# A change to a kernel

A Trainium2 kernel in raw Bass. Each change is traced through the code before it is run; then its result is given, and at the end why.

## The inputs

From the reference program:

~~~python
kernel_name = 'mk_seq_postln_d1_jaxref_r4_a4c088'
~~~

The reference program's inputs, by name, type and shape:

~~~text
L0_attn_hidden_states: float32 [2, 2048, 256]
L0_attn_w_qkv: float32 [1024, 256]
L0_attn_w_gated: float32 [512, 256]
L0_attn_w_proj: float32 [256, 512]
L0_attn_decay: float32 [8]
L0_ffn_w_gate: float32 [704, 256]
L0_ffn_w_up: float32 [704, 256]
L0_ffn_w_down: float32 [256, 704]
~~~

## The kernel

This version passes the check below. Parts that the changes do not touch are left out, as marked.

~~~python
from contextlib import ExitStack
import numpy as np
import concourse.bass as bass
from concourse import mybir
from concourse.alu_op_type import AluOpType as ALU
F32 = mybir.dt.float32
BF16 = mybir.dt.bfloat16
F32R = mybir.dt.float32r
U32 = mybir.dt.uint32
I32 = mybir.dt.int32
ACT = mybir.ActivationFunctionType
AX = mybir.AxisListType
P = 128
BATCH, SEQ, DM = 2, 2048, 256
QK, VD, HEADS = 256, 512, 8
DQ, DV = QK // HEADS, VD // HEADS
FF = 704
BLOCK = 16
KC = DM // P
CHUNKS = SEQ // P
TILES = BATCH * CHUNKS
PAIRS = QK // 2
GROUPS = 2
PER = HEADS // GROUPS
WIN = 2 * QK + 2 * VD
BANK = 512
GU = 2 * FF
GU_TILES = GU // P
VC = VD // P
# ... lines 30 to 42 left out
ROOT_K = 0.703952253 / ROOT_A
ROOT_C = 0.703952253 * 2.38924456 / ROOT_A
ROOT_1 = -(10.0 / 3.0) / ROOT_A ** 2
ROOT_2 = 5.0 / ROOT_A ** 4
POW_STEPS = 2 + P.bit_length() - 1
POW_PITCH = 264
LOOP_FROM, LOOP_TO = 4, TILES // 2 - 1
PIECES = LOOP_TO - LOOP_FROM
W4 = GU_TILES * DM + KC * FF
PIECE = W4 // PIECES
assert PIECE * PIECES == W4 and PIECE % BLOCK == 0
NORMS = HEADS + 1
ZEROED = 4
WARM = 5
LAG = 3
NORM_STEPS = 8
# ... lines 59 to 64 stand in the diff
            return ctx.enter_context(nc.sbuf_tensor(name, shape, dt))
        def psum(name, shape):
            return ctx.enter_context(nc.psum_tensor(name, shape, F32))
# ... lines 68 to 80 stand in the diff
        w4 = sb("w4", [P, W4])
        wgu_hi = sb("wgu_hi", [P, KC, GU], F32R)
        wgu_lo = sb("wgu_lo", [P, KC, GU], F32R)
        powers = sb("powers", [HEADS + 1, POW_PITCH])
        dcol = sb("dcol", [HEADS, 1])
        dq = sb("dq", [P, GROUPS, P])
        shared = sb("shared", [P, 7 * HEADS * P])
        def views(buffer, *shapes):
            parts, at = [], 0
            for shape in shapes:
                size = int(np.prod(shape))
                axes = "abc"[:len(shape)]
                dims = dict(zip(axes, shape))
                flat = buffer[:, at:at + size]
                parts.append(flat if len(shape) == 1 else flat.rearrange(f"p ({' '.join(axes)}) -> p {' '.join(axes)}", **dims))
# ... lines 96 to 102 stand in the diff
        xt = sb("xt", [P, 2, DM])
        tab = sb("tab", [P, 2, 2, PAIRS])
        qk_cos = sb("qk_cos", [P, 2, 2, PAIRS])
        qkT = sb("qkT", [P, 2 * GROUPS, P])
        qdT = sb("qdT", [P, GROUPS, P])
        kd = sb("kd", [P, QK])
        state = sb("state", [P, 2, GROUPS, DV])
        v_mean = sb("v_mean", [P, KC * HEADS])
        stats = sb("stats", [P, 6])
        moments = sb("moments", [P, 2, 1 + NORMS])
        var, root, rsq, fine, poly, rstd = (sb(k, [P, 2, NORMS]) for k in ("var", "root", "rsq", "fine", "poly", "rstd"))
        shift = sb("shift", [P, 2, 1])
        squares = sb("squares", [P, VD])
        opened = sb("opened", [P, 2, VD])
        gatedT_hi = sb("gatedT_hi", [P, VC * P], F32R)
        gatedT_lo = sb("gatedT_lo", [P, VC * P], F32R)
        wproj_hi = sb("wproj_hi", [P, VC, DM], F32R)
        wproj_lo = sb("wproj_lo", [P, VC, DM], F32R)
        resid = sb("resid", [P, 2, DM])
        x1 = sb("x1", [P, TILES, DM])
        def quantiser(name, cols, bufs, **given):
            return {"amax": sb(name + "_amax", [P, cols // BLOCK]), "inv": sb(name + "_inv", [P, cols // BLOCK]),
                    "scale": sb(name + "_scale", [P, bufs, cols // BLOCK]),
# ... lines 126 to 129 left out
        x_fp4 = quantiser("x", 2 * DM, 1)
        x_steps = sb("x_steps", [P, TILES, DM], BF16)
        x_scales = sb("x_scales", [P, TILES, DM // BLOCK])
        to_state = 2 * (2 * QK + 3 * VD)
        silu, h, hq, resid2, y_out, _, h_unit, h_packed = views(
            shared, (FF,), (FF,), (2, FF), (2, DM), (2, DM), (to_state - 4 * FF - 4 * DM,), (2, FF), (2, FF))
        h_steps, h_size = (h_packed[:, k].bitcast(BF16).rearrange("p (b k) -> p b k", k=FF) for k in range(2))
        (hT_hi, wdown_hi), (hT_lo, wdown_lo) = (
            views(w[:].rearrange("p c n -> p (c n)"), (2, FC * P), (FC, DM)) for w in (win_hi, win_lo))
        h_fp4 = quantiser("h", FF, 2, unit=h_unit, rounder=h_size)
        h_shifted = sem("h_shifted")
        xq = sb("xq", [P, 2, DM])
# ... lines 142 to 146 left out
        ld_const, ld_proj, ld_w4, ld_decay = (sem(s) for s in ("ld_const", "ld_proj", "ld_w4", "ld_decay"))
        ld_win = [sem(f"ld_win{j}") for j in range(WIN // BANK)]
# ... lines 149 to 155 left out
        win_hi_ready, win_lo_ready = sem("win_hi_ready"), [sem(f"win_lo{j}_ready") for j in range(WIN // BANK)]
# ... lines 157 to 163 left out
        scores_done, ret_ready = sem("scores_done"), sem("ret_ready")
        qd_ready, kd_ready = sem("qd_ready"), sem("kd_ready")
        out_done, upd_done = sem("out_done"), sem("upd_done")
        state_summed, state_placed = sem("state_summed"), sem("state_placed")
        squared, opened_ready, heads_summed, resid_stats_done, resid_summed = (
            sem(s) for s in ("squared", "opened_ready", "heads_summed", "resid_stats_done", "resid_summed"))
# ... lines 170 to 173 left out
        resid_done, x1_ready = sem("resid_done"), sem("x1_ready")
# ... lines 175 to 178 left out
        h_done = [sem("h0_done"), sem("h1_done")]
        hT_done, hT_hi_ready, hT_lo_ready, z_done = sem("hT_done"), sem("hT_hi_ready"), sem("hT_lo_ready"), sem("z_done")
        resid2_done, stats2_done, pair_step = sem("resid2_done"), sem("stats2_done"), sem("pair_step")
        pair_ready, out_ready, xq_ready = sem("pair_ready"), sem("out_ready"), sem("xq_ready")
        pow_rows = bass.AP(tensor=pow_dram.tensor, offset=0, ap=[[POW_PITCH, HEADS + 1], [1, POW_PITCH]])
        flip = wgu_lo[:, 0, 0:(HEADS + 1) * P].bitcast(F32).rearrange("p (h t) -> p h t", t=P)
        xt_dram = x_tok.rearrange("b (c p) k -> c b p k", p=P)
        xf_dram = x_feat.rearrange("b (k p) (c t) -> c b p k t", p=P, t=P)
        tab_dram = tables.rearrange("(c p) f w j -> c p f w j", p=P)
        out_dram = out.rearrange("b (c p) k -> c b p k", p=P)
        w4_gu = w4[:, 0:GU_TILES * DM].rearrange("p (r k) -> p r k", k=DM)
        w4_down = w4[:, GU_TILES * DM:W4].rearrange("p (r k) -> p r k", k=FF)
        raw, wproj = views(x1[:].rearrange("p t k -> p (t k)"), (KC, WIN), (VC, DM))
        GU_COLS = [(BANK * j, min(BANK, GU - BANK * j)) for j in range(3)]
        G1 = FF - BANK
        U1 = BANK - G1
# ... lines 195 to 200 stand in the diff
        spread = lambda t: t.unsqueeze(2).to_broadcast([P, t.shape[1], BLOCK])
        def need(eng, s, value):
            if not (isinstance(value, int) and value <= 0):
                eng.wait_ge(s, value)
        def both_loops(eng, body, ffn_body, finish):
            first, last = 2 * LOOP_FROM, 2 * LOOP_TO
            for n in range(-2, first):
                body(n, n % 2, None)
            with eng.Fori(LOOP_FROM, LOOP_TO) as i:
                for b in range(2):
                    body(2 * i + b, b, i - LOOP_FROM)
            for n in range(last, TILES):
                body(n, n % 2, None)
            ffn_body(-2, 0)
            ffn_body(-1, 1)
            for n in range(first):
                finish(n)
                ffn_body(n, n % 2)
            finish(first)
            with eng.Fori(LOOP_FROM, LOOP_TO) as i:
                for b in range(2):
                    ffn_body(2 * i + b, b)
            for n in range(last, TILES + 5):
                ffn_body(n, n % 2)
        def valid(n):
            return not isinstance(n, int) or 0 <= n < TILES
        def in_turn(n):
# ... lines 228 to 237 stand in the diff
            return [t for t in (n - 5, n - 4) if valid(t)]
        def columns(t, n):
            if not isinstance(n, int):
                return t[:, bass.ds((n - 5) * (t.shape[1] // TILES), 2 * (t.shape[1] // TILES))]
            tiles = tiles_of(n)
            return t[:, tiles[0] * (t.shape[1] // TILES):(tiles[-1] + 1) * (t.shape[1] // TILES)]
        def width(n):
            return DM * len(tiles_of(n))
        def loads(n, b):
            return 16 * ((n - b) // 2 + 1) if isinstance(n, int) else 8 * (n - b) + 16
        block = ctx.enter_context(nc.Block())
        @block.sync
        def _(sp):
            def load_xf(c, b):
                n = 2 * c + b
                need(sp, x_hi_ready, n - 1)
                need(sp, x_lo_ready, n - 1)
                sp.dma_start(xf[:, b], xf_dram[c, b]).then_inc(ld_xf[b], 16)
            def load_xt(c, b):
                need(sp, resid_done, 2 * c + b - 1)
                sp.dma_start(xt[:, b], xt_dram[c, b]).then_inc(ld_xt[b], 16)
            def load_tab(c):
                need(sp, cos_done, 2 * c)
                need(sp, sin_done, 2 * c)
                sp.dma_start(tab[:], tab_dram[c]).then_inc(ld_tab, 16)
            sp.dma_start(dcol[:], decay.rearrange("(h a) -> h a", a=1)).then_inc(ld_decay, 16)
            load_xf(0, 0)
            load_xf(0, 1)
            load_tab(0)
            sp.dma_start(ident[:], eye).then_inc(ld_const, 16)
            sp.wait_ge(pow_step, POW_STEPS)
            sp.dma_start(pow_rows, powers[:]).then_inc(pow_saved, 16)
            sp.wait_ge(pow_saved, 16)
            sp.dma_start(flip, bass.AP(tensor=pow_dram.tensor, offset=1, ap=[[1, P], [POW_PITCH, HEADS + 1], [1, P]])).then_inc(ld_flip, 16)
            for j in range(PER):
                src = bass.AP(tensor=pow_dram.tensor, offset=j * POW_PITCH + P + 1,
                             ap=[[0, DQ], [PER * POW_PITCH, GROUPS], [1, P]])
# ... lines 275 to 281 stand in the diff
            def load_chunk(c):
                load_xf(c + 1, 0)
                load_xf(c + 1, 1)
                load_tab(c + 1)
                for b in range(2):
                    load_xt(c - 1, b)
            load_chunk(1)
            with sp.Fori(2, CHUNKS - 1) as c:
                load_chunk(c)
            for c in (CHUNKS - 2, CHUNKS - 1):
                for b in range(2):
                    load_xt(c, b)
            def store(c, b):
                sp.wait_ge(out_ready, 2 * c + b + 1)
                sp.dma_start(out_dram[c, b], y_out[:, b]).then_inc(stored[b], 16)
            with sp.Fori(0, CHUNKS) as c:
                for b in range(2):
                    store(c, b)
            for b in range(2):
                sp.wait_ge(stored[b], 16 * CHUNKS)
        @block.scalar
        def _(act):
            for j in (1, 0, 2):
                cols = slice(BANK * j, BANK * (j + 1))
                act.dma_start(raw[:, :, cols], w_in.rearrange("(c p) n -> p c n", p=P)[:, :, cols]).then_inc(ld_win[j], 16)
            def split_x(n, b):
                act.wait_ge(ld_xf[b], loads(n, b))
                need(act, g_done, n - 1)
                act.activation(x_hi[:, b], xf[:, b], ACT.Copy).then_inc(x_hi_ready, 1)
            def copy_gatedT(n):
                act.wait_ge(gated_turned, n + 1)
                need(act, y_done, n)
                act.activation(gatedT_hi[:], turn[:], ACT.Copy).then_inc(gatedT_ready, 1)
            def round_x_from(n):
                act.wait_ge(x_fp4["step"], FP4_STEPS // 2 * (n - 2))
                part = x_fp4["rounder"][:, 0, 0:width(n)]
                act.activation(part, part, ACT.Copy, bias=ROUNDER_FROM, scale=ROUNDER_BY).then_inc(x_fp4["rounder_ready"], 2)
            def round_w_from(piece):
                act.wait_ge(w_fp4["step"], FP4_STEPS * (piece + 1))
                part = w_fp4["rounder"][:, 0]
                act.activation(part, part, ACT.Copy, bias=ROUNDER_FROM, scale=ROUNDER_BY).then_inc(w_fp4["rounder_ready"], 1)
            def size_h(n, b):
                act.wait_ge(h_fp4["step"], H_STEPS * (n + 1))
                act.activation(h_size[:, b], h_unit[:, b], ACT.Abs, scale=SIZE_BY).then_inc(h_fp4["rounder_ready"], 1)
            def copy_qkT(n):
                act.wait_ge(turned, n + 1)
                need(act, scores_done, n)
                need(act, qd_ready, n)
                act.activation(qkT[:].rearrange("p c t -> p (c t)"), turn[:], ACT.Copy).then_inc(qkT_ready, 1)
            def copy_v(n, b):
                act.wait_ge(v_done, n + 1)
                need(act, out_done, n - 1)
                act.activation(vs[:, b], proj[:, 1], ACT.Copy).then_inc(v_copied, 1)
            def open_gate(n, b):
                act.wait_ge(g_done, n + 1)
                need(act, opened_ready, n - 1)
                act.activation(gate[:, b], proj[:, 2], ACT.Silu).then_inc(gate_ready, 1)
# ... lines 339 to 345 stand in the diff
                need(act, gated_turned, n - 1)
                for k in range(HEADS):
                    cols = slice(DV * k, DV * (k + 1))
                    last = act.activation(gated[:, b, cols], opened[:, b, cols], ACT.Copy, scale=rstd[:, b, 1 + k:2 + k])
                last.then_inc(gated_ready, 1)
            def norm_x1(n):
                act.wait_ge(joint_ready, n)
                for row, t in enumerate((n - 5, n - 4)):
                    if valid(t):
                        act.activation(x1[:, t], resid[:, 1 - row], ACT.Identity, bias=shift[:, row], scale=rstd[:, row, 0:1]).then_inc(x1_ready, 1)
            def place_state(n, b):
                act.wait_ge(state_summed, n + 1)
# ... lines 358 to 364 stand in the diff
                    copy_qkT(n)
                if valid(n):
                    open_gate(n, b)
                if valid(n + 2) and not (isinstance(n, int) and n < 0):
                    split_x(n + 2, b)
                if in_turn(n - LAG):
                    copy_gatedT(n - LAG)
                if piece is not None and b == 1:
                    round_w_from(piece)
                for group in weights(n, 0):
                    turn_weights(group)
                if carried(n - 1):
                    place_state(n - 1, 1 - b)
                if valid(n - 2):
                    normalise_heads(n - 2, b)
                if b == 1 and tiles_of(n - 1):
                    round_x_from(n - 1)
# ... lines 382 to 388 stand in the diff
                for group in weights(n, 1):
                    turn_weights(group)
                if b == 0 and tiles_of(n):
                    norm_x1(n)
                for group in weights(n, 2):
                    turn_weights(group)
            act.wait_ge(zeroed, ZEROED)
            act.activation(squares[:, 0:1], moments[:, 0, 0:1], ACT.Silu)
            split_x(0, 0)
            for j in range(WIN // BANK):
                cols = slice(BANK * j, BANK * (j + 1))
                act.wait_ge(ld_win[j], 16)
                if j == 1:
                    act.wait_ge(v_centred, 1)
                act.activation(win_hi[:, :, cols], raw[:, :, cols], ACT.Copy).then_inc(win_hi_ready, 1)
            split_x(1, 1)
            def turn_weights(group):
                act.wait_ge(w_turned, group + 1)
                if group < len(GU_GROUPS):
                    c, r, m = GU_GROUPS[group]
                    act.activation(wgu_hi[:, c, P * r:P * (r + m)], proj[:, group % 3, 0:P * m], ACT.Copy).then_inc(w_hi_ready, 1)
# ... lines 410 to 412 left out
                old = DM if c + 2 == FC else BANK
                act.activation(wdown_hi[:, c:c + 2].rearrange("p c n -> p (c n)")[:, 0:old], src[:, 0:old], ACT.Copy).then_inc(w_hi_ready, 1)
                if old < BANK:
                    act.activation(wdown_hi[F_OLD:P, c + 1], src[F_OLD:P, old:BANK], ACT.Copy).then_inc(w_hi_ready, 1)
            def split_xq(n, b):
# ... lines 418 to 420 left out
                act.activation(xq_hi[:, b].rearrange("p c t -> p (c t)"), turn[:, 0:DM], ACT.Copy).then_inc(xq_hi_ready, 1)
            def open_ffn(n, part):
                act.wait_ge(gu_done[part], n + 1)
                need(act, h_done[1], n)
                cols = (0, BANK) if part == 0 else (BANK, FF)
                act.activation(silu[:, cols[0]:cols[1]], proj[:, part, 0:cols[1] - cols[0]], ACT.Silu).then_inc(silu_done[part], 1)
            def split_h(n, b):
                act.wait_ge(hT_done, n + 1)
                need(act, z_done, n - 1)
                act.activation(hT_hi[:, b, 0:BANK], score[:, 0], ACT.Copy)
                act.activation(hT_hi[:, b, BANK:], score[:, 1, 0:FC * P - BANK], ACT.Copy).then_inc(hT_hi_ready, 1)
            def norm_out(n, b):
                act.wait_ge(pair_ready, n + 2 - b)
                need(act, stored[b], loads(n, b) - 16)
                act.activation(y_out[:, b], resid2_of(n, b), ACT.Identity, bias=pair["shift"][:, b:b + 1], scale=pair["rstd"][:, b:b + 1]).then_inc(out_ready, 1)
# ... lines 436 to 449 left out
            def finish(n):
                if n < LAG:
                    copy_gatedT(TILES - LAG + n)
# ... lines 453 to 466 left out
        def _(dve):
            dve.memset(state_bd[:], 0.0).then_inc(zeroed, 1)
            dve.memset(powers[:], 0.0).then_inc(zeroed, 1)
            dve.memset(state[:], 0.0).then_inc(zeroed, 1)
            dve.memset(moments[:], 1.0).then_inc(zeroed, 1)
            dve.memset(w_fp4["scale"][:], 0.0).then_inc(w_fp4["ready"], 1)
# ... lines 473 to 475 left out
            dve.tensor_copy(powers[0:HEADS, P + 1:P + 2], dcol[:]).then_inc(pow_step, 1)
# ... lines 477 to 490 left out
            def rotate_sum(n, b):
# ... lines 492 to 495 left out
                half = rot[:, b].rearrange("p (w h o e) -> p w h o e", w=2, h=HEADS, o=2)
                qk_sin = proj[:, 0].rearrange("p (w o j) -> p w o j", w=2, o=2)
                part = lambda t, o: t[:, :, o].rearrange("p w (h e) -> p w h e", h=HEADS)
                dve.tensor_tensor(half[:, :, :, 0], part(qk_cos, 0), part(qk_sin, 1), ALU.subtract)
                dve.tensor_tensor(half[:, :, :, 1], part(qk_cos, 1), part(qk_sin, 0), ALU.add).then_inc(rot_ready, 1)
            def decay_q(n):
                dve.wait_ge(qkT_ready, n + 1)
                if isinstance(n, int) and n == 0:
                    dve.wait_ge(ld_dq, 16 * PER)
                need(dve, out_done, n)
                dve.tensor_tensor(qdT[:].rearrange("p g t -> p (g t)"), turn[:, 0:GROUPS * P],
                                  dq[:].rearrange("p g t -> p (g t)"), ALU.mult).then_inc(qd_ready, 1)
            def decay_scores(n):
                dve.wait_ge(scores_done, n + 1)
                if isinstance(n, int) and n == 0:
                    dve.wait_ge(mask_ready, 1)
                need(dve, out_done, n)
                dve.tensor_tensor(ret[:].rearrange("p (j g) t -> p j (g t)", g=GROUPS), row_scores,
                                  dmask[:].rearrange("p (j g) t -> p j (g t)", g=GROUPS), ALU.mult).then_inc(ret_ready, 1)
            def add_resid(n, b):
# ... lines 516 to 522 stand in the diff
            def apply_gate(n, b):
# ... lines 524 to 530 stand in the diff
                dve.wait_ge(squared, n + 1)
                dve.tensor_reduce(moments[:, b, 2:2 + HEADS], head_cols(squares[:]), AX.X, ALU.add).then_inc(heads_summed, 1)
            def resid_moments(n, b):
                dve.bn_aggr(moments[:, b, 0:2], stats[:]).then_inc(resid_summed, 1)
            def last_moments(n, b):
                dve.wait_ge(resid_stats_done, n + 1)
                resid_moments(n, 1 - b)
            def sum_state(n, b):
                dve.wait_ge(upd_done, n + 1)
                need(dve, state_placed, n - 1)
                need(dve, state_summed, n)
                for g in range(GROUPS):
                    last = dve.scalar_tensor_tensor(state[:, b, g], state[:, b, g], dq[:, g, P - 1:P], upd[:, g], ALU.mult, ALU.add)
                last.then_inc(state_summed, 1)
            def joint_done(n):
                return NORM_STEPS // 2 * (n - 2)
            def columns_of(n, t):
                return t if valid(n - 2) else t[:, :, 0:1]
            def joint_var(n):
                if valid(n - 2):
                    dve.wait_ge(heads_summed, n)
                need(dve, resid_summed, n - 3 if not isinstance(n, int) else min(n - 3, TILES))
                dve.tensor_scalar(columns_of(n, var[:]), columns_of(n, moments[:, :, 1:1 + NORMS]), EPS, None, ALU.add).then_inc(joint_step, 1)
            def joint_guess(n):
                dve.wait_ge(joint_step, joint_done(n) + 1)
                dve.tensor_scalar(columns_of(n, root[:]).bitcast(I32), columns_of(n, var[:]).bitcast(I32), -0.5, float(ROOT_GUESS),
                                  ALU.mult, ALU.add).then_inc(joint_step, 1)
# ... lines 558 to 565 left out
            def joint_fine(n):
                dve.wait_ge(joint_step, joint_done(n) + 4)
                dve.scalar_tensor_tensor(columns_of(n, fine[:]), columns_of(n, rsq[:]), ROOT_C, columns_of(n, root[:]),
                                         ALU.add, ALU.mult).then_inc(joint_step, 1)
# ... lines 570 to 576 left out
            def joint_poly(n):
                dve.wait_ge(joint_step, joint_done(n) + 7)
                g = columns_of(n, rsq[:])
                dve.scalar_tensor_tensor(columns_of(n, poly[:]), g, ROOT_1, g, ALU.add, ALU.mult).then_inc(joint_step, 1)
            def joint_root(n):
                dve.wait_ge(joint_step, joint_done(n) + 8)
                need(dve, gated_ready, n - 2 if not isinstance(n, int) else min(n - 2, TILES))
                need(dve, x1_ready, n - 5)
                dve.scalar_tensor_tensor(columns_of(n, rstd[:]), columns_of(n, poly[:]), ROOT_2, columns_of(n, fine[:]),
                                         ALU.add, ALU.mult).then_inc(rstd_ready, 2)
# ... lines 587 to 589 left out
            def x_max(n):
                dve.wait_ge(x1_ready, n - 3 if not isinstance(n, int) else min(n - 3, TILES))
                at = slice(0, width(n) // BLOCK)
                dve.tensor_reduce(x_fp4["amax"][:, at], over_blocks(columns(x1_flat, n)), AX.X, ALU.max, apply_absolute_value=True).then_inc(
# ... lines 594 to 596 left out
            def x_scale(n):
                at = slice(0, width(n) // BLOCK)
                dve.wait_ge(x_fp4["step"], x_done(n) + 1)
                dve.tensor_scalar(columns(scales_flat, n), x_fp4["amax"][:, at], 1.0 / FP4_MAX, SCALE_MIN, ALU.mult, ALU.max)
                dve.tensor_scalar(x_fp4["inv"][:, at], x_fp4["amax"][:, at], TIE_DOWN / FP4_MAX, SCALE_MIN * TIE_DOWN,
                                  ALU.mult, ALU.max).then_inc(x_fp4["step"], 1)
            def x_inverse(n):
                at = slice(0, width(n) // BLOCK)
                dve.wait_ge(x_fp4["step"], x_done(n) + 2)
                dve.reciprocal(x_fp4["inv"][:, at], x_fp4["inv"][:, at]).then_inc(x_fp4["step"], 1)
# ... lines 607 to 619 left out
            def w_scale(piece):
                dve.wait_ge(w_fp4["ready"], piece + 1)
                dve.wait_ge(w_fp4["step"], FP4_STEPS * piece + 1)
                dve.tensor_scalar(w_fp4["scale"][:, 0], w_fp4["amax"][:], 1.0 / FP4_MAX, SCALE_MIN, ALU.mult, ALU.max)
# ... lines 624 to 637 left out
            def h_scale(n, b):
                need(dve, h_fp4["ready"], n - 1)
                dve.wait_ge(h_fp4["step"], H_STEPS * n + 1)
                dve.tensor_scalar(h_fp4["scale"][:, b], h_fp4["amax"][:], 1.0 / FP4_MAX, SCALE_MIN, ALU.mult, ALU.max)
# ... lines 642 to 646 left out
            def h_shift(n, b):
                dve.wait_ge(h_fp4["rounder_ready"], n + 1)
                dve.scalar_tensor_tensor(h_unit[:, b], h_size[:, b], SIZE_FROM, h_unit[:, b], ALU.max, ALU.add).then_inc(h_shifted, 1)
# ... lines 650 to 653 left out
            def body(n, b, piece):
# ... lines 655 to 678 left out
                if in_turn(n - LAG):
                    split_gated(n - LAG)
                for group in weights(n, 0):
                    turn_weights(group)
                if carried(n):
# ... lines 684 to 701 left out
                if in_turn(n - LAG):
                    add_resid(n - LAG, 1 - b)
                    resid_stats(n - LAG, 1 - b)
                if valid(n):
                    sum_squares(n, b)
                if in_turn(n - LAG):
                    resid_moments(n - LAG, b)
                if b == 0 and tiles_of(n):
                    x_max(n)
                if isinstance(n, int) and n == -1:
                    dve.wait_ge(mask_turned, 1)
                    dve.tensor_copy(dmask[:].rearrange("p (j g) t -> p g j t", g=GROUPS),
                                    score.rearrange("p g (j t) -> p g j t", t=P)).then_inc(mask_ready, 1)
                if isinstance(n, int) and n == 0:
                    dve.wait_ge(wproj_hi_ready, 1)
                    dve.tensor_tensor(wproj_lo[:], wproj, wproj_hi[:].bitcast(F32), ALU.subtract).then_inc(wproj_lo_ready, 1)
                if isinstance(n, int) and n == 2 * LOOP_FROM - 1:
# ... lines 719 to 721 left out
            v_cols = raw[:, :, BANK:BANK + VD].rearrange("p c (h v) -> p c h v", v=DV)
            per_head = v_mean[:].rearrange("p (c h) -> p c h", c=KC)
            def split_win(part, order):
                cols = slice(BANK * part, BANK * (part + 1))
# ... lines 726 to 728 left out
            dve.tensor_reduce(per_head, v_cols, AX.X, ALU.add).then_inc(v_mean_ready, 1)
            dve.wait_ge(v_mean_ready, 1)
            for c in range(KC):
                last = dve.scalar_tensor_tensor(v_cols[:, c], per_head[:, c].unsqueeze(2).to_broadcast([P, HEADS, DV]), -1.0 / DV,
                                                v_cols[:, c], ALU.mult, ALU.add)
# ... lines 734 to 736 left out
            def turn_weights(group):
                dve.wait_ge(w_hi_ready, group + 1 + (group == W_GROUPS - 1))
                if group < len(GU_GROUPS):
                    c, r, m = GU_GROUPS[group]
                    cols = slice(P * r, P * (r + m))
# ... lines 742 to 746 left out
                old = DM if c + 2 == FC else BANK
                flat = lambda t: t[:, c:c + 2].rearrange("p c n -> p (c n)")[:, 0:old]
                last = dve.tensor_tensor(flat(wdown_lo), src[:, 0:old], flat(wdown_hi).bitcast(F32), ALU.subtract)
                if old < BANK:
                    dve.tensor_tensor(wdown_lo[F_OLD:P, c + 1], src[F_OLD:P, old:BANK], wdown_hi[F_OLD:P, c + 1].bitcast(F32), ALU.subtract)
# ... lines 752 to 754 left out
            def split_h0(n, b):
                dve.wait_ge(hT_hi_ready, n + 1)
                need(dve, z_done, n - 1)
                dve.tensor_tensor(hT_lo[:, b, 0:BANK], score[:, 0], hT_hi[:, b, 0:BANK].bitcast(F32), ALU.subtract)
            def split_h1(n, b):
                dve.tensor_tensor(hT_lo[:, b, BANK:], score[:, 1, 0:FC * P - BANK], hT_hi[:, b, BANK:].bitcast(F32),
                                  ALU.subtract).then_inc(hT_lo_ready, 1)
            def add_out(n, b):
                dve.wait_ge(z_done, n + 1)
                if isinstance(n, int) and n == 0:
                    dve.wait_ge(x1_ready, TILES - LAG)
                if not (isinstance(n, int) and n >= TILES - 4):
                    need(dve, out_ready, n - 1)
                dve.tensor_tensor(resid2_of(n, b), z_of(b), x1[:, n], ALU.add).then_inc(resid2_done, 1)
# ... lines 769 to 780 left out
            def pair_var(done):
                dve.wait_ge(pair_step, done + 1)
                dve.tensor_scalar(pair["var"][:], moments2[:, :, 1], EPS, None, ALU.add).then_inc(pair_step, 1)
            def pair_guess(done):
                dve.wait_ge(pair_step, done + 2)
                dve.tensor_scalar(pair["root"][:].bitcast(I32), pair["var"][:].bitcast(I32), -0.5, float(ROOT_GUESS), ALU.mult, ALU.add).then_inc(pair_step, 1)
# ... lines 787 to 792 left out
            def pair_fine(done):
                dve.wait_ge(pair_step, done + 5)
                dve.scalar_tensor_tensor(pair["fine"][:], pair["rsq"][:], ROOT_C, pair["root"][:], ALU.add, ALU.mult).then_inc(pair_step, 1)
# ... lines 796 to 801 left out
            def pair_poly(done):
                dve.wait_ge(pair_step, done + 8)
                dve.scalar_tensor_tensor(pair["poly"][:], pair["rsq"][:], ROOT_1, pair["rsq"][:], ALU.add, ALU.mult).then_inc(pair_step, 1)
            def pair_root(done):
                dve.wait_ge(pair_step, done + 9)
                dve.scalar_tensor_tensor(pair["rstd"][:], pair["poly"][:], ROOT_2, pair["fine"][:], ALU.add, ALU.mult).then_inc(pair_step, 1)
# ... lines 808 to 810 left out
            def split_xq(n, b):
                dve.wait_ge(xq_hi_ready, n + 1)
                dve.tensor_tensor(xq_lo[:, b].rearrange("p c t -> p (c t)"), turn[:, 0:DM],
                                  xq_hi[:, b].rearrange("p c t -> p (c t)").bitcast(F32), ALU.subtract).then_inc(xq_lo_ready, 1)
            def gate_up0(n):
# ... lines 816 to 818 left out
                dve.tensor_tensor(h[:, 0:U1], proj[:, 1, G1:BANK], silu[:, 0:U1], ALU.mult).then_inc(h_done[0], 1)
# ... lines 820 to 822 left out
            def split_gated(n):
                dve.wait_ge(gatedT_ready, n + 1)
                need(dve, y_done, n)
                dve.tensor_tensor(gatedT_lo[:], turn[:], gatedT_hi[:].bitcast(F32), ALU.subtract).then_inc(gatedT_lo_ready, 1)
            def ffn_body(n, b):
# ... lines 828 to 832 left out
                if quant:
                    for at in h_done:
                        dve.wait_ge(at, n)
# ... lines 836 to 890 left out
            def finish(n):
                if n == 0:
                    joint_chain(TILES)
                if n < LAG:
                    split_gated(TILES - LAG + n)
# ... lines 896 to 914 left out
        def _(pool):
            def decay_k(n, b):
                pool.wait_ge(rot_ready, n + 1)
                need(pool, upd_done, n)
                if isinstance(n, int) and n == 0:
                    pool.wait_ge(mask_ready, 1)
                weight = dmask[:, :, P - 1].rearrange("p (j g) -> p g j", g=GROUPS)
                for g in range(GROUPS):
                    last = pool.tensor_tensor(kd[:, P * g:P * (g + 1)].rearrange("p (j d) -> p j d", d=DQ),
                                              rot[:, b, QK + P * g:QK + P * (g + 1)].rearrange("p (j d) -> p j d", d=DQ),
                                              weight[:, g].unsqueeze(2).to_broadcast([P, PER, DQ]), ALU.mult)
# ... lines 926 to 932 left out
            def round_x1(n):
                unit, rounder = (x_fp4[k][:, 0, 0:width(n)] for k in ("unit", "rounder"))
                pool.wait_ge(x_fp4["rounder_ready"], n - 2)
                pool.tensor_tensor(unit, unit, rounder, ALU.add).then_inc(x_fp4["rounded"], 2)
# ... lines 937 to 942 left out
            def round_w4(piece):
                unit, rounder = w_fp4["unit"][:, 0], w_fp4["rounder"][:, 0]
                pool.wait_ge(w_fp4["rounder_ready"], piece + 1)
                pool.tensor_tensor(unit, unit, rounder, ALU.add).then_inc(w_fp4["rounded"], 1)
# ... lines 947 to 949 left out
                pool.tensor_tensor(over_blocks(w4[:, bass.ds(piece * PIECE, PIECE)]), over_blocks(unit), spread(w_fp4["scale"][:, 0]),
                                   ALU.mult).then_inc(w_fp4["ready"], 1)
            def body(n, b, piece):
                if carried(n):
                    decay_k(n, b)
                if valid(n + 2) and not (isinstance(n, int) and n < 0):
# ... lines 956 to 964 left out
            def split_win_gate():
                cols = slice(2 * BANK, WIN)
# ... lines 967 to 979 left out
            def rescale_h(n, b):
                need(pool, hT_done, n - 1)
                pool.wait_ge(h_fp4["rounded"], n + 1)
                pool.tensor_tensor(over_blocks(hq[:, b]), over_blocks(h_steps[:, b]), spread(h_fp4["scale"][:, b]), ALU.mult).then_inc(h_fp4["ready"], 1)
# ... lines 984 to 1000 left out
        def _(pe):
            def accumulate(dst, parts):
                for k, (lhs, rhs) in enumerate(parts):
                    last = pe.matmul(dst, lhs, rhs, start=k == 0, stop=k == len(parts) - 1)
                return last
            def wide(dst, lhs_hi, lhs_lo, rhs_hi, rhs_lo, cols):
                return accumulate(dst, [(lhs[:, c], rhs[:, c, cols]) for lhs, rhs in
                                        ((lhs_hi, rhs_hi), (lhs_hi, rhs_lo), (lhs_lo, rhs_hi)) for c in range(KC)])
            def project(n, b, part, done):
                if isinstance(n, int) and n == 0:
                    pe.wait_ge(win_lo_ready[part], 1)
                wide(proj[:, part], x_hi[:, b], x_lo[:, b], win_hi, win_lo, slice(BANK * part, BANK * (part + 1))).then_inc(done, 1)
# ... lines 1013 to 1016 left out
            def project_v(n, b):
                need(pe, v_copied, n)
                need(pe, ret_ready, n)
                project(n, b, 1, v_done)
            def project_gate(n, b):
                need(pe, gate_ready, n)
                need(pe, ret_ready, n)
                project(n, b, 2, g_done)
            def turn_qk(n, b):
                if isinstance(n, int) and n == 0:
                    pe.wait_ge(ld_const, 16)
                pe.wait_ge(rot_ready, n + 1)
                need(pe, gatedT_lo_ready, n - LAG)
                for m in range(2 * GROUPS):
                    last = pe.transpose(turn[:, P * m:P * (m + 1)], rot[:, b, P * m:P * (m + 1)], ident[:])
                last.then_inc(turned, 1)
            def scores(n):
                if isinstance(n, int) and n == 0:
                    pe.wait_ge(mask_ready, 1)
                pe.wait_ge(qkT_ready, n + 1)
# ... lines 1037 to 1042 stand in the diff
                        last = pe.matmul(row_scores[:, j, P * g:P * (g + 1)], qkT[rows, GROUPS + g], qkT[rows, g], start=True, stop=True)
                last.then_inc(scores_done, 1)
            def cross(n, b):
                pe.wait_ge(qd_ready, n + 1)
# ... lines 1047 to 1071 stand in the diff
                    pe.wait_ge(xq_lo_ready, n - (TILES - LAG) + 1)
                else:
                    pe.wait_ge(qd_ready, n + LAG + 1)
                for c in range(VC):
                    last = pe.transpose(turn[:, P * c:P * (c + 1)], gated[:, b, P * c:P * (c + 1)], ident[:])
                last.then_inc(gated_turned, 1)
            def project_out(n):
                pe.wait_ge(gatedT_lo_ready, n + 1)
# ... lines 1080 to 1087 stand in the diff
                    turn_qk(n, b)
                if valid(n + 1):
                    project_qk(n + 1, 1 - b)
                if valid(n):
                    scores(n)
                if in_turn(n - LAG):
                    turn_gated(n - LAG, 1 - b)
                if carried(n):
                    update(n, b)
                if valid(n):
                    cross(n, b)
                for group in weights(n, 0):
                    turn_weights(group)
                if valid(n + 1):
                    project_v(n + 1, 1 - b)
                if isinstance(n, int) and n == -1:
                    flip_mask()
                if valid(n):
                    mix(n, b)
                for group in weights(n, 1):
                    turn_weights(group)
                if in_turn(n - LAG):
                    project_out(n - LAG)
                if valid(n + 1):
                    project_gate(n + 1, 1 - b)
                for group in weights(n, 2):
                    turn_weights(group)
            def flip_mask():
                pe.wait_ge(ld_flip, 16)
                for g in range(GROUPS):
                    last = pe.matmul(score[:, g], flip[:, HEADS], flip[:, PER * g:PER * (g + 1)], start=True, stop=True)
# ... lines 1119 to 1125 stand in the diff
                    for left in (rot_ready, v_copied, gate_ready, ret_ready):
                        pe.wait_ge(left, TILES)
                need(pe, w_lo_ready, group - 2)
                if group < len(GU_GROUPS):
                    c, r, count = GU_GROUPS[group]
                    for m in range(count):
                        last = pe.transpose(proj[:, group % 3, P * m:P * (m + 1)], w4_gu[:, r + m, P * c:P * (c + 1)], ident[:])
                else:
                    c = 2 * (group - len(GU_GROUPS))
                    for m in range(2):
                        for r in range(KC):
                            last = pe.transpose(proj[:, group % 3, DM * m + P * r:DM * m + P * (r + 1)],
                                                w4_down[:, r, F_AT[c + m]:F_AT[c + m] + P], ident[:])
                last.then_inc(w_turned, 1)
            def gate_up(n, b, j):
                lo, width = GU_COLS[j]
                if j == 0:
                    pe.wait_ge(xq_lo_ready, n + 1)
                    if isinstance(n, int) and n == 0:
                        pe.wait_ge(w_lo_ready, W_GROUPS)
                need(pe, silu_done[0] if j == 0 else h_done[0] if j == 1 else h_done[1], n)
                wide(proj[:, j, 0:width], xq_hi[:, b], xq_lo[:, b], wgu_hi, wgu_lo, slice(lo, lo + width)).then_inc(gu_done[j], 1)
            def turn_h(n, b):
                pe.wait_ge(h_fp4["ready"], n + 1)
                need(pe, hT_lo_ready, n)
                for c in range(FC):
                    last = pe.transpose(score[:, c // 4, P * (c % 4):P * (c % 4 + 1)], hq[:, b, F_AT[c]:F_AT[c] + P], ident[:])
                last.then_inc(hT_done, 1)
            def turn_xq(n, b):
                pe.wait_ge(xq_ready, n + 1)
                if isinstance(n, int) and n <= LAG:
                    pe.wait_ge(gatedT_lo_ready, TILES - LAG + n)
                need(pe, xq_lo_ready, n)
                for c in range(KC):
                    last = pe.transpose(turn[:, P * c:P * (c + 1)], xq[:, b, P * c:P * (c + 1)], ident[:])
                last.then_inc(xT_done, 1)
            def down(n, b):
                pe.wait_ge(hT_lo_ready, n + 1)
                need(pe, resid2_done, n - 1)
                if isinstance(n, int) and n == 1:
                    pe.wait_ge(resid_done, TILES)
                accumulate(z_of(b), [(t[:, b, P * c:P * (c + 1)], w[:, c]) for t, w in
# ... lines 1168 to 1180 left out
            def finish(n):
                if 1 <= n <= LAG:
                    project_out(TILES - LAG - 1 + n)
                if n < LAG:
                    turn_gated(TILES - LAG + n, (TILES - LAG + n) % 2)
            both_loops(pe, body, ffn_body, finish)
def xpos_tables():
    pair = np.arange(PAIRS, dtype=np.float64)
    scale_vec = ((2.0 * pair + 0.4 * QK) / (1.4 * QK)).astype(np.float32).astype(np.float64)
# ... lines 1190 to 1192 left out
    scale = scale_vec[None, :] ** (pos[:, None].astype(np.float64) / 512.0)
    by = (scale * DQ ** -0.5, 1.0 / scale)
    return np.stack([np.stack([f(angle) * s for s in by], 1) for f in (np.cos, np.sin)], 1).astype(np.float32)
def kernel(L0_attn_hidden_states, L0_attn_w_qkv, L0_attn_w_gated, L0_attn_w_proj, L0_attn_decay,
# ... lines 1197 to 1201 left out
    rows = [wqkv[o + e:o + QK:2] for o in (0, QK) for e in (0, 1)] + [wqkv[2 * QK:], np.asarray(L0_attn_w_gated)]
    ins = {
        "x_tok": x,
        "x_feat": x.transpose(0, 2, 1),
        "w_in": np.concatenate(rows, 0).T,
        "w_proj": np.asarray(L0_attn_w_proj).T,
# ... lines 1208 to 1216 left out
    pow_dram = nc.dram_tensor("pow_dram", (HEADS, P, POW_PITCH), F32, kind="Internal").ap()
# ... lines 1218 to 1221 left out
~~~

## The check

Each version is built for the chip and then run in the instruction-level simulator with its race detector on. The run must end, and the outputs must be finite and agree with the reference within bounds. A version can fail by a data race, a semaphore race, a deadlock, NaN or inf, wrong values, a read of memory that it has not written, or a refusal by the build. The simulator fills memory that was never written with NaN and refuses most reads of bytes that still belong to an earlier tile.

## Change 1, to the kernel above

~~~diff
--- before.py
+++ after.py
@@ -59,6 +59,9 @@
 PAIR_STEPS = 10
 def slot(h):
     return 2 * (h % PER) + h // PER
+def place(h):
+    g, j = divmod(h, PER)
+    return PER * (j // 2) + 2 * g + j % 2
 def retention_ffn(nc, x_tok, x_feat, w_in, w_proj, w_gu, w_down, decay, tables, eye, pow_dram, out):
     with ExitStack() as ctx:
         def sb(name, shape, dt=F32):
@@ -68,13 +71,12 @@
         def sem(name):
             return ctx.enter_context(nc.semaphore(name))
         turn = psum("turn", [P, BANK])
-        wide_banks = psum("wide_banks", [P, 5, BANK])
+        wide_banks = psum("wide_banks", [P, 7, BANK])
         proj, score = wide_banks[:, 0:3], wide_banks[:, 3:5]
         row_scores = wide_banks[:, 1:5, 0:GROUPS * P]
-        mixed = psum("mixed", [P, BANK])
-        upd_y = psum("upd_y", [P, GROUPS * DV + DM])
-        upd = upd_y[:, 0:GROUPS * DV].rearrange("p (g v) -> p g v", v=DV)
-        y = upd_y[:, GROUPS * DV:]
+        mixed = wide_banks[:, 5:7, DM:BANK]
+        y = score[:, 1, DM:BANK]
+        upd = wide_banks[:, 6, 0:GROUPS * DV].rearrange("p (g v) -> p g v", v=DV)
         ident = sb("ident", [P, P])
         win_hi = sb("win_hi", [P, KC, WIN], F32R)
         win_lo = sb("win_lo", [P, KC, WIN], F32R)
@@ -96,7 +98,7 @@
                 at += size
             return parts
         rot, vs, gate, gated, state_bd, ret, dmask = views(
-            shared, (2, 2 * QK), (2, VD), (2, VD), (2, VD), (2, GROUPS, PER * DV), (HEADS, P), (HEADS, P))
+            shared, (2, 2 * QK), (2, VD), (2, VD), (2, VD), (2, GROUPS, 2 * DV), (HEADS, P), (HEADS, P))
         xf = sb("xf", [P, 2, KC, P])
         x_hi = sb("x_hi", [P, 2, KC, P], F32R)
         x_lo = sb("x_lo", [P, 2, KC, P], F32R)
@@ -195,6 +197,7 @@
         GU_GROUPS = [(c, r, min(4, GU_TILES - r)) for c in range(KC) for r in range(0, GU_TILES, 4)]
         W_GROUPS = len(GU_GROUPS) + FC // 2
         W_PARTS = [range(0, 3), range(3, 5), range(5, W_GROUPS)]
+        halves = lambda t: t.rearrange("p (r c) -> p r c", r=2)
         head_cols = lambda t: t.rearrange("p (h v) -> p h v", v=DV)
         x1_flat, steps_flat, scales_flat = (t[:].rearrange("p t k -> p (t k)") for t in (x1, x_steps, x_scales))
         over_blocks = lambda t: t.rearrange("p (b e) -> p b e", e=BLOCK)
@@ -228,10 +231,12 @@
             return valid(n) and valid(n + LAG)
         def weights(n, part):
             return W_PARTS[part] if isinstance(n, int) and n == TILES - 1 else ()
+        def y_of(n):
+            return wide_banks[:, 6, 0:DM] if isinstance(n, int) and n >= TILES - LAG else y
         def resid2_of(n, b):
             return (resid if isinstance(n, int) and n // 2 == TILES // 2 - 2 else resid2)[:, b]
         def z_of(b):
-            return (y if b else mixed[:, 0:DM])
+            return wide_banks[:, 5 + b, 0:DM]
         def carried(n):
             return valid(n) and valid(n + BATCH)
         def tiles_of(n):
@@ -275,7 +280,8 @@
                 sp.dma_start(dq[DQ * j:DQ * (j + 1)], src).then_inc(ld_dq, 16)
             load_xf(1, 0)
             load_xf(1, 1)
-            sp.dma_start(wproj[:], w_proj.rearrange("(c p) n -> p c n", p=P)).then_inc(ld_proj, 16)
+            for r in range(2):
+                sp.dma_start(wproj[:, 2 * r:2 * r + 2], w_proj.rearrange("(g r p) n -> r p g n", g=GROUPS, p=P)[r]).then_inc(ld_proj, 16)
             sp.dma_start(w4_gu, w_gu.rearrange("(r p) k -> p r k", p=P)).then_inc(ld_w4, 16)
             sp.dma_start(w4_down, w_down.rearrange("(r p) k -> p r k", p=P)).then_inc(ld_w4, 16)
             load_tab(1)
@@ -339,7 +345,7 @@
             def square_heads(n):
                 act.wait_ge(out_done, n + 1)
                 need(act, heads_summed, n)
-                act.activation(squares[:], mixed[:], ACT.Square, scale=DV ** -0.5).then_inc(squared, 1)
+                act.activation(halves(squares[:]), mixed, ACT.Square, scale=DV ** -0.5).then_inc(squared, 1)
             def normalise_heads(n, b):
                 act.wait_ge(rstd_ready, n + 2 - b)
                 act.wait_ge(opened_ready, n + 1)
@@ -358,7 +364,7 @@
                 act.wait_ge(out_done, n + 1)
                 for j in range(PER):
                     rows = slice(DQ * j, DQ * (j + 1))
-                    last = act.activation(state_bd[rows, b, :, DV * j:DV * (j + 1)], state[rows, b], ACT.Copy)
+                    last = act.activation(state_bd[rows, b, :, DV * (j % 2):DV * (j % 2 + 1)], state[rows, b], ACT.Copy)
                 last.then_inc(state_placed, 1)
             def body(n, b, piece):
                 if valid(n):
@@ -382,7 +388,7 @@
                 if valid(n + 1):
                     copy_v(n + 1, 1 - b)
                 if isinstance(n, int) and n == 0:
-                    act.wait_ge(ld_proj, 16)
+                    act.wait_ge(ld_proj, 32)
                     act.activation(wproj_hi[:], wproj, ACT.Copy).then_inc(wproj_hi_ready, 1)
                 if valid(n):
                     square_heads(n)
@@ -516,7 +522,7 @@
                 dve.wait_ge(y_done, n + 1)
                 dve.wait_ge(ld_xt[b], loads(n, b))
                 need(dve, x1_ready, n - 1)
-                dve.tensor_tensor(resid[:, b], y, xt[:, b], ALU.add).then_inc(resid_done, 1)
+                dve.tensor_tensor(resid[:, b], y_of(n), xt[:, b], ALU.add).then_inc(resid_done, 1)
             def resid_stats(n, b):
                 dve.wait_ge(resid_done, n + 1)
                 dve.bn_stats(stats[:], resid[:, b]).then_inc(resid_stats_done, 1)
@@ -524,7 +530,8 @@
                 dve.wait_ge(squared, n + 1)
                 dve.wait_ge(gate_ready, n + 1)
                 need(dve, gated_ready, n - 1)
-                dve.tensor_tensor(opened[:, b], mixed[:], gate[:, b], ALU.mult).then_inc(opened_ready, 1)
+                dve.tensor_tensor(opened[:, b].rearrange("p (r g c) -> p r g c", r=2, g=GROUPS), mixed.rearrange("p r (g c) -> p r g c", g=GROUPS),
+                                  gate[:, b].rearrange("p (g r c) -> p r g c", g=GROUPS, r=2), ALU.mult).then_inc(opened_ready, 1)
             def sum_squares(n, b):
                 need(dve, resid_stats_done, n - LAG + 1)
                 need(dve, joint_ready, n - b)
@@ -1037,6 +1044,7 @@
                 pe.wait_ge(v_copied, n + 1)
                 pe.wait_ge(gate_ready, n + 1)
                 need(pe, ret_ready, n)
+                need(pe, resid_done, n - LAG)
                 for g in range(GROUPS):
                     for j in range(PER):
                         rows = slice(DQ * j, DQ * (j + 1))
@@ -1047,25 +1055,31 @@
                 need(pe, state_placed, n - 1)
                 need(pe, opened_ready, n)
                 for g in range(GROUPS):
-                    pe.matmul(mixed[:, PER * DV * g:PER * DV * (g + 1)], qdT[:, g], state_bd[:, b, g],
-                              start=g == 0, stop=False, skip_group_check=True)
+                    for r in range(2):
+                        rows = slice(2 * DQ * r, 2 * DQ * (r + 1))
+                        last = pe.matmul(mixed[:, r, 2 * DV * g:2 * DV * (g + 1)], qdT[rows, g], state_bd[rows, b, g],
+                                         start=g == 0, stop=False, skip_group_check=True)
+                if carried(n):
+                    last.then_inc(upd_done, 1)
             def mix(n, b):
                 pe.wait_ge(ret_ready, n + 1)
+                if carried(n):
+                    pe.wait_ge(state_summed, n + 1)
                 for k in range(HEADS):
-                    last = pe.matmul(mixed[:, DV * k:DV * (k + 1)], ret[:, slot(k)], vs[:, b, DV * k:DV * (k + 1)],
-                                     start=False, stop=k == HEADS - 1, skip_group_check=True)
+                    r, at = place(k) // PER, place(k) % PER
+                    last = pe.matmul(mixed[:, r, DV * at:DV * (at + 1)], ret[:, slot(k)], vs[:, b, DV * k:DV * (k + 1)],
+                                     start=False, stop=k >= HEADS - 2, skip_group_check=True)
                 last.then_inc(out_done, 1)
             def update(n, b):
                 pe.wait_ge(kd_ready, n + 1)
                 pe.wait_ge(v_copied, n + 1)
                 need(pe, state_summed, n)
-                need(pe, resid_done, n - LAG)
+                need(pe, opened_ready, n)
                 for g in range(GROUPS):
                     for j in range(PER):
                         k = PER * g + j
-                        last = pe.matmul(upd[DQ * j:DQ * (j + 1), g], kd[:, DQ * k:DQ * (k + 1)], vs[:, b, DV * k:DV * (k + 1)],
-                                         start=True, stop=True)
-                last.then_inc(upd_done, 1)
+                        pe.matmul(upd[DQ * j:DQ * (j + 1), g], kd[:, DQ * k:DQ * (k + 1)], vs[:, b, DV * k:DV * (k + 1)],
+                                  start=True, stop=True)
             def turn_gated(n, b):
                 pe.wait_ge(gated_ready, n + 1)
                 if isinstance(n, int) and n >= TILES - LAG:
@@ -1080,8 +1094,11 @@
                 if isinstance(n, int) and n == 0:
                     pe.wait_ge(wproj_lo_ready, 1)
                 need(pe, resid_done, n)
-                pe.wait_ge(state_summed, n + LAG + 1 if not isinstance(n, int) else min(n + LAG + 1, TILES - BATCH))
-                accumulate(y, [(t[:, P * c:P * (c + 1)], w[:, c]) for t, w in
+                if isinstance(n, int) and n >= TILES - LAG:
+                    pe.wait_ge(opened_ready, TILES)
+                else:
+                    pe.wait_ge(ret_ready, n + LAG + 1)
+                accumulate(y_of(n), [(t[:, P * c:P * (c + 1)], w[:, c]) for t, w in
                                ((gatedT_hi, wproj_hi), (gatedT_hi, wproj_lo), (gatedT_lo, wproj_hi)) for c in range(VC)]).then_inc(y_done, 1)
             def body(n, b, piece):
                 if valid(n):
@@ -1119,7 +1136,7 @@
                 last.then_inc(mask_turned, 1)
             pe.wait_ge(zeroed, 1)
             for _ in range(WARM):
-                pe.matmul(turn[:], state_bd[:, 0, 0, 0:P], state_bd[:, 0].rearrange("p g v -> p (g v)"), start=True, stop=True)
+                pe.matmul(turn[:], state_bd[:, 0, 0], state_bd[:].rearrange("p b g v -> p (b g v)"), start=True, stop=True)
             def turn_weights(group):
                 if group == 0:
                     pe.wait_ge(w_fp4["ready"], PIECES + 1)
~~~

### Trace

1. Hunks in order.
- `place(h)`: a new head order.
- PSUM: `wide_banks` grows to 7 banks; `mixed` becomes columns 256:512 of banks 5 and 6, `y` bank 4 columns 256:512, `upd` bank 6 columns 0:128.
- `state_bd` narrows to `2 * DV`, so `ret` and `dmask` move down in `shared`.
- `halves` is added.
- `y_of` is added and `z_of` becomes banks 5 and 6.
- `wproj` is loaded by two DMAs; `ld_proj` is waited at 32.
- `square_heads` uses `halves`; `place_state` uses `j % 2` columns.
- `add_resid` reads `y_of(n)`.
- `apply_gate` multiplies through 4-D views.
- `scores` waits on `resid_done`; `cross` is split in row halves and carries `upd_done`; `mix` waits on `state_summed` and uses `place`; `update` waits on `opened_ready` and loses its increment; `project_out` has new waits; the warm-up operands change.

2. Space. PSUM was turn 1 + 5 + mixed 1 + upd_y 1 = 8 banks; it is now 1 + 7 = 8. In `shared`, the four leading views take 4 x 1024 = 4096 floats; `state_bd` now spans 4096:4608, `ret` 4608:5632, `dmask` 5632:6656, within 7168. Warm-up: `state_bd[:, 0, 0]` is [128,128] and the moving operand is 2*2*128 = 512 columns. Both fit one bank, and `zeroed` covers the bytes.

3. Do the two row tiles of `cross` collide? The r=0 matmuls use rows 0:64 and always write bank 5; the r=1 matmuls use rows 64:128 and always write bank 6. The Trainium skill (PSUM) says different row tiles must not write one bank at once; `mixed[:, r, ...]` keeps them apart.

4. Do accumulation bits in bank 6 survive? PE order is `update`, `cross`, `mix`. `update` writes `upd` with `start=True` and clears bank 6 bits; `cross` g=0 then starts both banks; g=1 with `start=False` finds clear bits and overwrites; `mix` adds. Clearing bits leaves the `upd` data, as the skill states. The sums are sound. The stop flag: heads 6 and 7 have places 6 and 7, both r=1, so bank 5 never gets `stop=True`. The skill says last_mm has no hardware effect, and the matmuls carry `skip_group_check=True`; how the builder treats that is not printed.

5. Does `sum_state` read bank 6 while PE writes it? `upd_done` now rides on the last `cross` matmul, and matmuls complete in order. `mix` waits `state_summed, n + 1` when carried. At n=0: update, cross, upd_done=1, sum_state, state_summed=1, mix. At n=29: state_summed=30. At n=30 and 31 neither increment nor wait exists. `cross(31)` needs state_placed 30, which the 30 carried tiles give.

6. Is that a cycle? `sum_state(n)` needs upd_done, state_placed n-1 and state_summed n, all from `cross(n)` or earlier tiles. `apply_gate(n)` needs `mix(n)`, hence must follow `sum_state(n)` on the DVE queue; that order lies in lines 684 to 701, left out. On ACT, `copy_v(n+1)` needs `project_v(n+1)`, issued before `mix(n)`, so no loop appears there.

7. Does `update(n)` overwrite or collide with readers of `mixed(n-1)` in bank 6? It waits `opened_ready, n`; `apply_gate` itself waits `squared, n + 1`, so the ACT read is over as well.

8. Bank 4. `scores(n)` waits `resid_done, n - LAG`, so tile n-4's `y` has been read. `project_out(n-3)` waits `ret_ready` at n+1, so `decay_scores(n)` has left bank 4, and `resid_done` covers the previous `y`. At n=31, tile 28 waits ret_ready 32, which is reached. Tiles 29 to 31 go to bank 6 after `opened_ready, TILES`, and `down(1)` waits `resid_done, TILES` before taking that bank.

9. Head order of `mixed`. Head h = 4g + j, r = j // 2. `cross` puts it at half r, column 128g + 64(j % 2), since `state_bd` columns are `DV * (j % 2)`. `mix`: place = 4r + 2g + j%2, at = 2g + j%2, column 64*at, the same. In 128-column chunks, `mixed` chunk 2r+g holds the heads of original chunk 2g+r. Example: chunk 1 (r=0, g=1) holds heads 4, 5; chunk 2 (r=1, g=0) holds heads 2, 3.

10. Does `wproj` follow? `"(g r p) n -> r p g n"` puts row chunk 2g+r at `wproj[:, 2r+g]`. It agrees with `mixed`. Two increments of 16 make 32, and the wait is for the full 32. `squares` is stored through `halves` as (r, 256), the same order; the rstd of index k then scales columns 64k of `opened`, consistently.

11. Does `gate` follow? `gate` is `silu(proj[:, 2])`, whose weights are `np.asarray(L0_attn_w_gated)` in original order; no hunk permutes them. So output chunk 2r+g needs gate chunk 2g+r. The line:
`opened[:, b].rearrange("p (r g c) -> p r g c", ...)`, `mixed.rearrange("p r (g c) -> p r g c", ...)`, `gate[:, b].rearrange("p (g r c) -> p g r c", g=GROUPS, r=2)`.
The first two have axes (r, g, c); the third has axes (g, r, c) and is not transposed. All three are [128, 2, 2, 128], so no shape check separates them.

12. By hand, element [first, second] of the gate view is column 256*first + 128*second.
- [0,0]: heads 0,1 by gate 0,1; right.
- [0,1]: mixed r=0, g=1 = heads 4,5; gate column 128 = heads 2,3; wrong.
- [1,0]: mixed r=1, g=0 = heads 2,3; gate column 256 = heads 4,5; wrong.
- [1,1]: heads 6,7; right.
Half the heads are multiplied by another head's gate, for every tile. The per-head scale comes from `squares` of the ungated `mixed`, so nothing later undoes it, and `wproj` rows follow the heads of `mixed`, not those of the gate.

13. Is the instruction legal? DVE takes one PSUM operand (`mixed`) and one SBUF operand, with fp32 output to SBUF. It runs.

14. Weighing. Bank sharing is covered by the printed waits in steps 5, 7 and 8. Lesser risks are the unseen DVE order and the missing stop on bank 5. The certain fault is the gate view in `apply_gate`: values stay finite, but four of eight heads carry the wrong gate through projection, residual and FFN. The forecast is finite outputs that miss the reference.

Verdict before the run: it gives wrong values (chance of passing: 4 in 100).

### Result

The version passed the check.

## Why change 1 passed

A near version failed with a data race:

~~~text
PsumBankConflict: PSUM bank conflict (core 0): DVE READ(wide_banks) and the earlier PE WRITE(wide_banks) both use PSUM bank 5, partitions 0-31, and nothing orders them: the earlier instruction is PE instruction #2283 and engine DVE is only synchronized with PE instructions through #2251.
Prior Instruction I-4088 :  PE Matmult out=[dt.float32@wide_banks_set+2176:[[3584, 128], [1, 128]]] in=[dt.float32@ident_set:[[128, 128], [1, 128]], dt.float32@shared_set+1984:[[7168, 128], [1, 128]]] start_tensor_calc=True stop_tensor_calc=True is_transpose=True tile_size=(128, 128) tile_position=(0, 0)  update:S[hT_done]++1
[cut]
~~~

From that version to this one:

~~~diff
--- before.py
+++ after.py
@@ -232,4 +232,6 @@
         def weights(n, part):
             return W_PARTS[part] if isinstance(n, int) and n == TILES - 1 else ()
+        def y_of(n):
+            return wide_banks[:, 6, 0:DM] if isinstance(n, int) and n >= TILES - LAG else y
         def resid2_of(n, b):
             return (resid if isinstance(n, int) and n // 2 == TILES // 2 - 2 else resid2)[:, b]
@@ -521,5 +523,5 @@
                 dve.wait_ge(ld_xt[b], loads(n, b))
                 need(dve, x1_ready, n - 1)
-                dve.tensor_tensor(resid[:, b], y, xt[:, b], ALU.add).then_inc(resid_done, 1)
+                dve.tensor_tensor(resid[:, b], y_of(n), xt[:, b], ALU.add).then_inc(resid_done, 1)
             def resid_stats(n, b):
                 dve.wait_ge(resid_done, n + 1)
@@ -1093,6 +1095,9 @@
                     pe.wait_ge(wproj_lo_ready, 1)
                 need(pe, resid_done, n)
-                pe.wait_ge(ret_ready, n + LAG + 1 if not isinstance(n, int) else min(n + LAG + 1, TILES))
-                accumulate(y, [(t[:, P * c:P * (c + 1)], w[:, c]) for t, w in
+                if isinstance(n, int) and n >= TILES - LAG:
+                    pe.wait_ge(opened_ready, TILES)
+                else:
+                    pe.wait_ge(ret_ready, n + LAG + 1)
+                accumulate(y_of(n), [(t[:, P * c:P * (c + 1)], w[:, c]) for t, w in
                                ((gatedT_hi, wproj_hi), (gatedT_hi, wproj_lo), (gatedT_lo, wproj_hi)) for c in range(VC)]).then_inc(y_done, 1)
             def body(n, b, piece):
~~~

The tight place is bank 4 at the attention-to-FFN handover. `y` is `score[:, 1, DM:BANK]`, and `turn_h` transposes into `score[:, c // 4, ...]`, so both use `wide_banks` bank 4. The last projections run in `finish`: `project_out(TILES - LAG - 1 + n)` for n = 1 to 3, tiles 29 to 31.

The near version kept those in `y`. Its message names a PE transpose at `wide_banks` offset 2176 = 4*512 + 128, updating `hT_done`: `turn_h`, c = 5. PSUM bank 5 is `wide_banks` bank 4, since `turn` takes the first bank. The DVE read is likely `add_resid` of a late tile. Columns 128:256 and 256:512 are disjoint, but the message's rule, and the PSUM page's, goes by bank and quadrant.

Here `y_of(n)` sends tiles 29 to 31 to `wide_banks[:, 6, 0:DM]`. `pe.wait_ge(opened_ready, TILES)` closes the last `mixed` readers, `need(pe, resid_done, n)` covers the previous tile's read, and `down(1)` waits `resid_done, TILES` before `z_of(1)` takes bank 6. `add_resid` reads through the same `y_of`.

Values hold because the gate view is `"p (g r c) -> p r g c"`, matching `mixed` and the `wproj` load. The simulator pass does not settle the chip; no chip run is shown.

The trace in hindsight. Step 11 went wrong: it set down the gate view as `"p (g r c) -> p g r c"`. The printed hunk has `"p (g r c) -> p r g c"`, the transposition that the step called missing. Output axes were assumed to repeat the input grouping. Copying the pattern exactly gives element [0,1] = gate column 256, heads 4 and 5, and [1,0] = column 128, heads 2 and 3. These match `mixed`, so step 12's two "wrong" entries and step 14's verdict fall.

Step 8 followed tiles 29 to 31 to bank 6 and named the two waits that protect it, but did not ask why they leave bank 4. No step visited `turn_h`, whose `score[:, c // 4, ...]` reaches that bank in the FFN. Step 4's count is right: heads 6 and 7 both land in r=1, and the run did not fail on the missing stop for bank 5.

To carry over. When a change permutes heads, copy each rearrange pattern exactly and evaluate one off-diagonal element before calling it wrong. When an accumulator moves into a shared PSUM bank, also check the next phase's writers of that bank, even at disjoint columns.
